# A change to a kernel

A Trainium2 kernel in raw Bass. Each change is traced through the code before it is run; then its result is given, and at the end why.

## The inputs

From the reference program:

~~~python
kernel_name = 'mk_adaln_d1_jaxref_r4_4acef3'
_drawn_inputs = setup_inputs
def setup_inputs(seed: int=0):
    np.random.seed(seed)
    _w = jnp.asarray
    def _L0_attn_setup():
        import jax, jax.numpy as jnp
        import numpy as np
        import math
        D_MODEL = 512
        NUM_HEADS = 16
        HEAD_DIM = D_MODEL // NUM_HEADS
        key = jax.random.key(seed)
        k_x, k_wqkv, k_bqkv, k_wo, k_bo = jax.random.split(key, 5)
        B, S = (2, 512)
        scale = 1.0 / math.sqrt(D_MODEL)
        return {'x': jax.random.normal(k_x, (B, S, D_MODEL), dtype=jnp.float32), 'w_qkv': jax.random.normal(k_wqkv, (3 * D_MODEL, D_MODEL), dtype=jnp.float32) * scale, 'b_qkv': jax.random.normal(k_bqkv, (3 * D_MODEL,), dtype=jnp.float32) * 0.01, 'w_out': jax.random.normal(k_wo, (D_MODEL, D_MODEL), dtype=jnp.float32) * scale, 'b_out': jax.random.normal(k_bo, (D_MODEL,), dtype=jnp.float32) * 0.01}
    _L0_attn_in = _L0_attn_setup()
    def _L0_ffn_setup():
        import jax, jax.numpy as jnp
        import numpy as np
        H = 512
        F = 352
        E = 64
        TOP_K = 6
        CAP = 128
        SCALE = 1.0
        F_SH = 2 * F
        B, S = (1, 512)
        key = jax.random.key(seed)
        ks = jax.random.split(key, 8)
        s = 0.02
        return {'hidden_states': jax.random.normal(ks[0], (B, S, H), jnp.float32), 'gate_w': jax.random.normal(ks[1], (E, H), jnp.float32) * s, 'w_gate': jax.random.normal(ks[2], (E, H, F), jnp.float32) * s, 'w_up': jax.random.normal(ks[3], (E, H, F), jnp.float32) * s, 'w_down': jax.random.normal(ks[4], (E, F, H), jnp.float32) * s, 'sh_gate': jax.random.normal(ks[5], (F_SH, H), jnp.float32) * s, 'sh_up': jax.random.normal(ks[6], (F_SH, H), jnp.float32) * s, 'sh_down': jax.random.normal(ks[7], (H, F_SH), jnp.float32) * s}
    _L0_ffn_in = _L0_ffn_setup()
    _L0_c = _w((lambda *s: np.random.randn(*s).astype(np.float32) * 0.05)(2, 512))
    _L0_wmod = _w((lambda *s: np.random.randn(*s).astype(np.float32) * 0.05)(512, 6 * 512) * 512 ** (-0.5))
    _d = {'L0_attn_x': _L0_attn_in['x'], 'L0_attn_w_qkv': _L0_attn_in['w_qkv'], 'L0_attn_b_qkv': _L0_attn_in['b_qkv'], 'L0_attn_w_out': _L0_attn_in['w_out'], 'L0_attn_b_out': _L0_attn_in['b_out'], 'L0_ffn_gate_w': _L0_ffn_in['gate_w'], 'L0_ffn_w_gate': _L0_ffn_in['w_gate'], 'L0_ffn_w_up': _L0_ffn_in['w_up'], 'L0_ffn_w_down': _L0_ffn_in['w_down'], 'L0_ffn_sh_gate': _L0_ffn_in['sh_gate'], 'L0_ffn_sh_up': _L0_ffn_in['sh_up'], 'L0_ffn_sh_down': _L0_ffn_in['sh_down'], 'L0_c': _L0_c, 'L0_wmod': _L0_wmod}
    _x0 = _d['L0_attn_x']
    _d['L0_attn_x'] = jax.random.normal(jax.random.fold_in(jax.random.key(seed), 1), (2, 1024, 512), dtype=_x0.dtype)
    del _x0
    return _d
def setup_inputs(seed=0):
    import zlib
    import numpy as np
    out = dict(_drawn_inputs(seed))
    spreads = {}
    factors = {'L0_attn_b_qkv': 8.0,
     'L0_attn_b_out': 8.0,
     'L0_ffn_gate_w': 8.0,
     'L0_ffn_w_gate': 8.0,
     'L0_ffn_w_up': 8.0,
     'L0_ffn_w_down': 8.0,
     'L0_ffn_sh_gate': 4.014,
     'L0_ffn_sh_up': 3.924,
     'L0_ffn_sh_down': 3.919}
    for name, (base, spread) in spreads.items():
        noise = np.random.default_rng([zlib.crc32(name.encode()), seed]).standard_normal(out[name].shape)
        drawn = base * np.exp(spread * noise) if base else spread * noise
        out[name] = jnp.asarray(drawn.astype(out[name].dtype))
    for name, factor in factors.items():
        out[name] = (out[name] * factor).astype(out[name].dtype)
    return out
~~~

## The kernel

This version passes the check below. Parts that the changes do not touch are left out, as marked.

~~~python
from contextlib import ExitStack
import concourse.bass as bass
from concourse import mybir
P = 128
F32 = mybir.dt.float32
F32R = mybir.dt.float32r
BF16 = mybir.dt.bfloat16
U32 = mybir.dt.uint32
ACT = mybir.ActivationFunctionType
ALU = mybir.AluOpType
AX_X = mybir.AxisListType.X
B, S, D = 2, 1024, 512
T = B * S
KD = D // P
NT = T // P
TB = S // P
# ... lines 17 to 19 left out
GT = 4
GN = GT * P
NGRP = T // GN
HB = S // GN
E, F, TOPK, CAP = 64, 352, 6, 128
# ... lines 25 to 30 left out
EPS = 1e-5
# ... lines 32 to 34 left out
SA, CA, GA, SB, CB, GB = range(6)
START, DSTART = 1, 16
UNROLL = 4
class Arena:
    def __init__(self, tensor, words):
        self.tensor, self.words, self.used = tensor, words, 0
    def carve(self, shape, dt=F32):
        words = 1
        for n in shape[1:]:
            words *= n
        if dt is BF16:
            words = (words + 1) // 2
        v = self.tensor[0:shape[0], self.used:self.used + words]
        self.used += words
        assert self.used <= self.words, (self.used, self.words)
        if dt is not F32:
            v = v.bitcast(dt)
        if len(shape) == 3:
            v = v.rearrange("p (a b) -> p a b", b=shape[2])
        elif len(shape) == 4:
            v = v.rearrange("p (a b c) -> p a b c", b=shape[2], c=shape[3])
        return v
def build(nc, x, wqkv, bqkv, wo, bo, gatew, wgu, wd, shgu, shd, c, wmod, out):
    x_rows = x.rearrange("(t p) d -> p t d", p=P)
    out_rows = out.rearrange("(t p) d -> p t d", p=P)
    h2_dram = nc.dram_tensor("h2_dram", [TD, D], F32, kind="Internal").ap()
    y_dram = nc.dram_tensor("y_dram", [TD, D], F32, kind="Internal").ap()
    oT_dram = nc.dram_tensor("oT_dram", [D, T], F32, kind="Internal").ap()
    slot_dram = nc.dram_tensor("slot_dram", [CAP * E, 2], F32, kind="Internal").ap()
    h2_rows = h2_dram.rearrange("(t p) d -> p t d", p=P)
    y_rows = y_dram.rearrange("(t p) d -> p t d", p=P)
    oT_cols = oT_dram.rearrange("(k p) t -> p k t", p=P)
    with ExitStack() as ctx:
        def sb(name, shape, dt=F32, scope=ctx):
            return scope.enter_context(nc.sbuf_tensor(name, shape, dt))
        def sem(name):
            return ctx.enter_context(nc.semaphore(name))
        def wait_alone(eng, what, value):
            eng.wait_ge(what, value)
            eng.nop(nofuse=True)
        psum = ctx.enter_context(nc.psum_tensor("psum", [P, 8, 512], F32))
        ident = sb("ident", [P, P])
        ident_bf = sb("ident_bf", [P, P], BF16)
# ... lines 78 to 85 stand in the diff
        iota_e = sb("iota_e", [P, E])
        tok_id = sb("tok_id", [P, GT])
        attention_scope = ctx.enter_context(ExitStack())
# ... lines 89 to 121 stand in the diff
        xn_ready = sem("xn_ready")
        h_mm = sem("h_mm")
        h_out = sem("h_out")
# ... lines 125 to 154 stand in the diff
                               allow_small_or_imprecise_dtypes=True).then_inc(const_g, 1)
                nc.gpsimd.iota(tok_id[:, :], [[P, GT]], base=0, channel_multiplier=1,
                               allow_small_or_imprecise_dtypes=True).then_inc(const_g, 1)
                nc.gpsimd.iota(empty[:, :, 0], [[0, E]], base=T, channel_multiplier=1,
                               allow_small_or_imprecise_dtypes=True).then_inc(const_g, 1)
                pool.wait_ge(const_v, 5)
                nc.gpsimd.affine_select(out=ident[:, :], in_=ident[:, :], compare_op=ALU.not_equal, fill=1.0,
                                        base=0, pattern=[[-1, P]], channel_multiplier=1).then_inc(const_g, 1)
                nc.gpsimd.affine_select(out=ident_bf[:, :], in_=ident_bf[:, :], compare_op=ALU.not_equal,
                                        fill=1.0, base=0, pattern=[[-1, P]], channel_multiplier=1)\
                    .then_inc(const_g, 1)
                nc.gpsimd.affine_select(out=mask_bf[:, :], in_=mask_bf[:, :], compare_op=ALU.is_ge, fill=MASKED,
# ... lines 167 to 290 stand in the diff
        ks = [sb(f"ks{b}", [P, HG, S], F32R, scope) for b in range(B)]
        words2 = 23552
        carve = Arena(sb("arena2", [P, words2], scope=scope), words2).carve
        wg = carve([P, KD * 3, P])
        part_hi = [carve([P, S]) for _ in range(2)]
        part_lo = [carve([P, S]) for _ in range(2)]
        vT = carve([P, S])
        v = [carve([P, TB, P]) for _ in range(B)]
        prob = carve([P, 4, S])
        pT = carve([P, 2, HG, TB * P])
        low = carve([P, 2, HG])
        den = carve([P, 2, HG])
        rden = carve([P, 2, HG])
        rden_T = carve([P, 2, P])
        bqs = carve([P, NG])
        oS = carve([P, B, S])
        wg_in = sem("wg_in")
        bqs_ready = sem("bqs_ready")
        t_ready = [sem("t_ready_act"), sem("t_ready_dve")]
        t_free = [sem("t_free_act"), sem("t_free_dve")]
        split_done = sem("split_done")
        parts_in = [sem("parts_in0"), sem("parts_in1")]
        s_ready = sem("s_ready")
# ... lines 314 to 323 left out
        units = [(i, h) for i in range(TB) for h in range(HG)]
# ... lines 325 to 330 left out
        for n, (i, h) in enumerate(units):
# ... lines 332 to 345 left out
        def pairs(step):
            def run(eng):
                with eng.Fori(0, NG - 1) as g:
                    for b in range(B):
                        step(g, b, False)
                for b in range(B):
                    step(NG - 1, b, b == B - 1)
# ... lines 353 to 359 left out
        def empty_proj(eng, mine, it, p, m, g, b):
# ... lines 361 to 363 left out
            half = slice(n * GN, (n + 1) * GN)
            def project(dst, part, scale, bias):
                bias = bias[:, g:g + 1] if isinstance(g, int) else bias[:, bass.ds(g, 1)]
                if mine == 0:
                    return nc.scalar.activation(dst, src, ACT.Identity, bias=bias, scale=scale)
                return nc.vector.tensor_scalar(dst, src, scale, bias, ALU.mult, ALU.add)
            if kind in ("q", "k"):
                part = "qk".index(kind)
                args = (part, (-SCALE, 1.0)[part], (bqs, bq[:, 1, :])[part])
                project(part_lo[part][:, half], *args)
                project(part_hi[part][:, half].bitcast(F32R), *args).then_inc(t_free[mine], 1)
            elif kind == "v":
# ... lines 376 to 380 left out
        def empty_unit(eng, mine, it, m, last):
# ... lines 382 to 387 left out
            if i >= 2:
                eng.wait_ge(pv_done, it * TB + i - 1)
# ... lines 390 to 393 left out
        def split(dve, it, p, m):
# ... lines 395 to 398 left out
            part = "qk".index(kind)
            half = slice(n * GN, (n + 1) * GN)
            dve.wait_ge(t_free[mine], START + use_no(it, m) + 1)
            nc.vector.tensor_tensor(part_lo[part][:, half], part_lo[part][:, half], part_hi[part][:, half],
                                    ALU.subtract).then_inc(split_done, 1)
        with nc.Block() as block:
            @block.sync
            def _(sp):
                def load_w(g):
                    sp.dma_start(wg, wqkv[g].rearrange("p (a c) -> p a c", c=P)).then_inc(wg_in, 16)
                def lay_parts(splits, b):
                    for part, buf, which in ((0, qs[b], (0, 0, 1, 1)), (1, ks[b], (0, 1, 0, 1))):
                        sp.wait_ge(split_done, splits + 2 * (part + 1))
                        for h in range(HG):
                            for row, lo in enumerate(which):
                                src = (part_lo if lo else part_hi)[part]
                                sp.dma_start(buf[row * HD:(row + 1) * HD, h, :].bitcast(F32),
                                             src[h * HD:(h + 1) * HD, :]).then_inc(parts_in[b], 16)
                def step(g, b, last):
                    it = g * B + b
                    if not last:
                        lay_parts(it * SPLITS + SPLITS, successor(g, b)[1])
                    if b == 0 and not isinstance(g, int):
                        m = of_proj[5]
                        sp.wait_ge(t_ready[m % 2], use_no(it, m) + 1)
                        load_w(g + 1)
                    sp.wait_ge(o_done, START + it * TB + TB)
                    sp.dma_start(oT_cols[:, g, b * S:(b + 1) * S] if isinstance(g, int) else
                                 oT_cols[:, bass.ds(g, 1), b * S:(b + 1) * S].rearrange("p a t -> p (a t)"),
                                 oS[:, b, :]).then_inc(o_stored[b], 16)
                for b in range(B):
# ... lines 430 to 438 stand in the diff
                    kind, n = PROJ[p]
                    if p == 0:
                        pe.wait_ge(wg_in, n_w * 16)
                    pe.wait_ge(t_free[m % 2], START + use_no(it, m))
                    if kind == "vt":
                        mv = (4 + n) if it is None else of_proj[4 + n]
                        pe.wait_ge(t_free[mv % 2], START + use_no(it, mv) + 1)
                        for j in range(4):
                            last = nc.tensor.transpose(psum[:, BANKS[m % 2], j * P:(j + 1) * P],
                                                       vT[:, (n * 4 + j) * P:(n * 4 + j + 1) * P], ident[:, :])
                    else:
                        part = "qkv".index(kind)
                        for k in range(KD):
                            last = nc.tensor.matmul(psum[:, BANKS[m % 2], :], wg[:, k * 3 + part, :],
                                                    hT[:, k, b * S + n * GN:b * S + (n + 1) * GN],
                                                    start=(k == 0), stop=(k == KD - 1))
                    last.then_inc(t_ready[m % 2], 1)
                def scores(it, b, n):
                    i, h = units[n]
                    if n >= 2:
                        pe.wait_ge(probs, it * NU + n - 1)
                    s = s_bank(n)
# ... lines 461 to 467 left out
                def turn(it, n, last_it):
                    i, h = units[n]
                    pe.wait_ge(probs, it * NU + n + 1)
                    for m in of_unit[n]:
                        j0 = uses[m][2]
                        mu = unit_use(m, last_it)
                        pe.wait_ge(t_free[mu % 2], START + use_no(it, mu))
                        for j in range(j0, min(i + 1, j0 + 4)):
                            last = nc.tensor.transpose(psum[:, BANKS[mu % 2], (j - j0) * P:(j - j0 + 1) * P],
                                                       prob[:, n % 4, j * P:(j + 1) * P], ident[:, :])
                        last.then_inc(t_ready[mu % 2], 1)
                def values(it, b, i, last_it):
                    mu = unit_use(of_unit[4 * i + 3][-1], last_it)
                    for m in (mu - 1, mu):
                        pe.wait_ge(t_free[m % 2], START + use_no(it, m) + 1)
                    if i == 0:
                        pe.wait_ge(o_done, START + it * TB)
                    elif i >= 2:
                        pe.wait_ge(o_done, START + it * TB + i - 1)
                    bank = O_BANKS[i % 2]
                    for j in range(i + 1):
                        for h in range(HG):
                            last = nc.tensor.matmul(psum[h * HD:(h + 1) * HD, bank, 0:P],
                                                    v[b][:, j, h * HD:(h + 1) * HD], pT[:, i % 2, h, j * P:(j + 1) * P],
                                                    start=(j == 0), stop=(j == i))
                    last.then_inc(pv_done, 1)
                    pe.wait_ge(rden_ready, START + it * TB + i + 1)
                    for h in range(HG):
                        last = nc.tensor.matmul(psum[h * HD:(h + 1) * HD, bank, P:2 * P],
                                                rden[:, i % 2, h:h + 1].broadcast_to([P, HD]), ident[:, :],
                                                start=True, stop=True)
                    last.then_inc(rb_done, 1)
                def step(g, b, last):
                    it = g * B + b
                    g2, b2 = successor(g, b)
                    for n in range(NU):
# ... lines 504 to 508 left out
                        if n % HG == 0 and n:
                            values(it, b, n // HG - 1, last)
# ... lines 511 to 514 left out
                    values(it, b, TB - 1, last)
# ... lines 516 to 522 left out
            def _(act):
                act.sem_inc(t_free[0], START)
                act.wait_ge(bqs_ready, 1)
                def exps(it, n):
# ... lines 527 to 529 left out
                    if h == 0 and not (isinstance(it, int) and i < 2):
                        act.wait_ge(rden_ready, START + it * TB + i - 1)
                    nc.scalar.activation(prob[:, n % 4, 0:w], s_bank(n)[:, 0:w], ACT.Exp,
                                         bias=low[:, i % 2, h:h + 1], scale=-1.0,
                                         accum_out=den[:, i % 2, h:h + 1]).then_inc(probs, 1)
                def step(g, b, last):
                    it = g * B + b
# ... lines 537 to 557 left out
            def _(dve):
                dve.sem_inc(t_free[1], START)
                dve.sem_inc(o_done, START)
                dve.sem_inc(rden_ready, START)
                nc.vector.tensor_scalar(bqs, bq[:, 0, :], -SCALE, None, ALU.mult).then_inc(bqs_ready, 1)
# ... lines 563 to 568 left out
                def combine(it, i, b, g):
                    dve.wait_ge(rb_done, it * TB + i + 1)
# ... lines 571 to 574 left out
                    dve.wait_ge(rb_copied, it * TB + i + 1)
                    nc.vector.tensor_tensor(oS[:, b, i * P:(i + 1) * P], psum[:, O_BANKS[i % 2], 0:P],
                                            rden_T[:, i % 2, :], ALU.mult).then_inc(o_done, 1)
                def step(g, b, last):
                    it = g * B + b
                    g2, b2 = successor(g, b)
                    for n in range(NU):
# ... lines 582 to 590 left out
                        if n % HG == HG - 1:
                            i = n // HG
                            dve.wait_ge(probs, it * NU + n + 1)
                            nc.vector.reciprocal(rden[:, i % 2, :], den[:, i % 2, :]).then_inc(rden_ready, 1)
# ... lines 595 to 599 left out
                    combine(it, TB - 1, b, g)
# ... lines 601 to 609 left out
        xs = sb("xs", [P, NT, D])
        hT = sb("late_a", [P, KD, T])
        oT = sb("late_b", [P, KD, T])
        arena = sb("arena", [P, 20 * 1024])
        used = [0]
        def carve(shape, dt=F32, at=None):
            n = 1
            for s in shape[1:]:
                n *= s
            words = n if dt is not BF16 else (n + 1) // 2
            start = used[0] if at is None else at
            if at is None:
                used[0] += words
                assert used[0] <= 20 * 1024, used[0]
            v = arena[0:shape[0], start:start + words]
            if dt is not F32:
                v = v.bitcast(dt)
            if len(shape) == 3:
                v = v.rearrange("p (a b) -> p a b", b=shape[2])
            elif len(shape) == 4:
                v = v.rearrange("p (a b c) -> p a b c", b=shape[2], c=shape[3])
            return v
        woT = carve([P, KD, D])
        gw = carve([P, KD, E])
        sgu = carve([P, KD * (2 * SC - 1), P])
        sd = carve([P, SC, D])
        yT = carve([P, KD, GN])
        h2 = yT.rearrange("p k (t x) -> p (k t x)", x=P).rearrange("p (t d) -> p t d", d=D)
        h2T = carve([P, KD, GN])
        guS = carve([P, SC, GN])
        silu = hT[:, 0, 0:2 * GN].rearrange("p (a b) -> p a b", b=GN)
        x_mod = hT[:, 1, 0:2 * D].rearrange("p (a b) -> p a b", b=D)
        scr = hT[:, 2, :]
        hot = scr[:, 0:GT * TOPK * E].rearrange("p (t k e) -> p t k e", k=TOPK, e=E)
        scr2 = hT[:, 3, :]
        hot_pos = scr2[:, 0:GT * TOPK * E].rearrange("p (t k e) -> p t k e", k=TOPK, e=E)
        c3 = [0]
        base3 = hT[:, 1, 2 * D:T]
        def c3arve(shape, dt=F32):
# ... lines 649 to 654 left out
            assert c3[0] <= T - 2 * D
# ... lines 656 to 667 left out
        boga = c3arve([P, KD, B])
# ... lines 669 to 673 left out
        top = sb("top", [P, GT, 8])
        top_i = sb("top_i", [P, GT, 8], U32)
        top_f = c3arve([P, GT, 8])
        picked = sb("picked", [P, GT, E], BF16)
        carry = sb("carry", [P, E])
        carry_bf = sb("carry_bf", [P, E], BF16)
        gsum = sb("gsum", [P, E])
        pos_k = sb("pos_k", [P, GT, TOPK])
        over = sb("over", [P, GT, TOPK])
        dest = sb("dest", [P, GT, TOPK])
        dest_u = sb("dest_u", [P, GT, TOPK], U32)
        entry = sb("entry", [P, GT, TOPK, 2])
# ... lines 686 to 716 left out
        with nc.Block() as block:
            @block.sync
            def _(sp):
                sp.sem_inc(h2_out, DSTART)
                sp.dma_start(woT, wo).then_inc(wo_in, 16)
                sp.dma_start(oT[:, :, 0:GN], oT_cols[:, :, 0:GN]).then_inc(oT_in, 16)
                sp.dma_start(xs[:, 0:GT, :], x_rows[:, 0:GT, :]).then_inc(x3_in, 16)
# ... lines 724 to 728 left out
                sp.dma_start(oT[:, :, GN:T], oT_cols[:, :, GN:T]).then_inc(oT_in, 16)
                sp.dma_start(xs[:, GT:NT, :], x_rows[:, GT:NT, :]).then_inc(x3_in, 16)
                with sp.Fori(0, NGRP) as it:
                    sp.wait_ge(h2_ready, it * GT + GT)
                    sp.dma_start(h2_rows[:, bass.ds(it * GT, GT), :], h2).then_inc(h2_out, 16)
                sp.wait_ge(h2_out, DSTART + 16 * NGRP)
            @block.gpsimd
            def _(pool):
                with pool.Fori(0, NGRP) as it:
                    wait_alone(pool, dest_ready, it + 1)
                    for t in range(GT):
                        for k in range(TOPK):
                            pool.indirect_dma_start(
                                out=slot_dram, out_offset=bass.IndirectOffsetOnAxis(ap=dest_u[:, t, k:k + 1], axis=0),
                                in_=entry[:, t, k, :], in_offset=None, bounds_check=CAP * E - 1,
                                oob_is_err=False).then_inc(scattered, 16)
                pool.wait_ge(scattered, DSTART + NGRP * GT * TOPK * 16)
            @block.tensor
            def _(pe):
                pe.wait_ge(wo_in, 16)
                pe.wait_ge(oT_in, 32)
                with pe.Fori(0, NGRP) as it:
                    pe.wait_ge(sd_done, START + it * GT)
                    for j in range(KD):
                        for k in range(KD):
                            last = nc.tensor.matmul(psum[:, j, :], woT[:, k, j * P:(j + 1) * P],
                                                    oT[:, k, bass.ds(it * GN, GN)], start=(k == 0), stop=(k == KD - 1))
# ... lines 756 to 802 left out
                    for t in range(GT):
                        if t >= 2:
                            pe.wait_ge(sd_done, START + it * GT + t - 1)
# ... lines 806 to 811 left out
            def _(act):
                act.wait_ge(bg_ready, 1)
                with act.Fori(0, B) as b:
                    with act.Fori(0, HB) as m:
                        it = b * HB + m
                        act.wait_ge(h2_out, DSTART + it * 16)
                        for j in (0, 2):
                            act.wait_ge(y_mm, it * KD + j + 1)
                            nc.scalar.activation(yT[:, j, :], psum[:, j, :], ACT.Identity,
                                                 bias=boga[:, j, bass.ds(b, 1)],
                                                 scale=modT[:, GA, j, bass.ds(b, 1)]).then_inc(y_act, 1)
                        act.wait_ge(l2_var, it + 1)
                        nc.scalar.activation(std3, var3, ACT.Sqrt).then_inc(l2_std, 1)
# ... lines 825 to 837 left out
            def _(dve):
                dve.sem_inc(sd_done, START)
                for b in range(B):
                    i_ = nc.vector.tensor_tensor(boga[:, :, b], boT[:, :], modT[:, GA, :, b], ALU.mult)
# ... lines 842 to 845 left out
                with dve.Fori(0, B) as b:
                    with dve.Fori(0, HB) as m:
                        it = b * HB + m
                        dve.wait_ge(h2_out, DSTART + it * 16)
                        for j in (1, 3):
                            dve.wait_ge(y_mm, it * KD + j + 1)
                            nc.vector.tensor_scalar(yT[:, j, :], psum[:, j, :], modT[:, GA, j, bass.ds(b, 1)],
                                                    boga[:, j, bass.ds(b, 1)], ALU.mult, ALU.add).then_inc(y_dve, 1)
                        N2 = 3 * GT + 1
                        for t in range(GT):
                            xt = xs[:, bass.ds(it * GT + t, 1), :].rearrange("p a d -> p (a d)")
                            dve.wait_ge(yt_mm, it * GT + t + 1)
                            nc.vector.tensor_tensor(xt, xt, psum[:, 4 + t, :], ALU.add).then_inc(x1_done, 1)
                            wait_alone(dve, x1_done, it * GT + t + 1)
                            nc.vector.bn_stats(stats3[:, t, :], xt).then_inc(l2_v, 1)
# ... lines 861 to 864 left out
                        nc.vector.tensor_scalar(var3, mv3[:, :, 1], EPS, None, ALU.add).then_inc(l2_var, 1)
                        dve.wait_ge(l2_std, it + 1)
                        nc.vector.reciprocal(rstd3, std3).then_inc(l2_v, 1)
                        dve.wait_ge(l2_v, it * N2 + 2 * GT + 1)
                        for t in range(GT):
# ... lines 870 to 872 left out
                            nc.vector.scalar_tensor_tensor(out=x_mod[:, t % 2, :], in0=xt, scalar=mv3[:, t, 0:1], in1=r1,
                                                           op0=ALU.subtract, op1=ALU.mult).then_inc(l2_v, 1)
                            dve.wait_ge(l2_v, it * N2 + 2 * GT + 2 + t)
                            nc.vector.scalar_tensor_tensor(out=h2[:, t, :], in0=x_mod[:, t % 2, :],
                                                           scalar=rstd3[:, t:t + 1], in1=r2,
                                                           op0=ALU.mult, op1=ALU.add).then_inc(h2_ready, 1)
# ... lines 879 to 890 left out
                        nc.vector.tensor_tensor(lsub, lg,
                                                lmax.rearrange("p (t o) -> p t o", o=1).broadcast_to([P, GT, E]),
                                                ALU.subtract).then_inc(r_sub, 1)
# ... lines 894 to 899 left out
                        wait_alone(dve, scattered, DSTART + it * GT * TOPK * 16)
                        for t in range(GT):
                            i_ = nc.vector.max(top[:, t, :], lexp[:, t, :])
                        then(i_)
                        for t in range(GT):
                            i_ = nc.vector.max_index(top_i[:, t, :], top[:, t, :], lexp[:, t, :])
                        then(i_)
                        then(nc.vector.tensor_copy(top_f, top_i[:, :, :]))
                        for t in range(GT):
                            i_ = nc.vector.tensor_tensor(
# ... lines 910 to 913 left out
                        with nc.allow_low_precision(reason="zeros and ones, exact in bfloat16"):
                            for t in range(GT):
                                i_ = nc.vector.tensor_reduce(picked[:, t, :], hot[:, t].rearrange("p k e -> p e k"),
                                                             AX_X, ALU.add)
                        i_.then_inc(pick_ready, 1)
# ... lines 919 to 924 left out
                        for t in range(GT):
                            i_ = nc.vector.tensor_tensor(
# ... lines 927 to 930 left out
                        for t in range(GT):
                            i_ = nc.vector.tensor_reduce(pos_k[:, t, :], hot_pos[:, t], AX_X, ALU.add)
# ... lines 933 to 946 left out
                        for _ in range(NR - step[0]):
                            dve.sem_inc(r_v, 1)
# ... lines 949 to 954 left out
                        for t in range(GT):
# ... lines 956 to 961 left out
                            nc.vector.tensor_tensor(xt, xt, x_mod[:, t % 2, :], ALU.add).then_inc(sd_done, 1)
# ... lines 963 to 1011 left out
        with nc.Block() as block:
            @block.sync
            def _(sp):
                sp.dma_start(slots, slot_dram.rearrange("(p e) w -> p e w", e=E)).then_inc(slots_in, 16)
# ... lines 1016 to 1025 left out
            def _(pool):
                def gather(e, i, u):
# ... lines 1028 to 1031 left out
                    nc.gpsimd.tensor_copy(get_idx[u][:, :], slot_tok[:, bass.ds(e, 1)]).then_inc(get_ready, 1)
# ... lines 1033 to 1039 left out
                def step(i, u):
                    e = i * UNROLL + u
                    nc.gpsimd.tensor_copy(add_idx[u][:, :], slot_tok[:, bass.ds(e, 1)]).then_inc(add_ready, 1)
                    pool.wait_ge(add_ready, e + 1)
                    wait_alone(pool, d_out, e + 1)
                    wait_alone(pool, added, DSTART + e * 16)
                    pool.indirect_dma_start(
                        out=y_dram, out_offset=bass.IndirectOffsetOnAxis(ap=add_idx[u][:, 0:1], axis=0),
                        in_=dsc[u], in_offset=None, compute_op=ALU.add,
                        bounds_check=TD - 1, oob_is_err=True).then_inc(added, 16)
# ... lines 1050 to 1054 left out
                pool.wait_ge(added, DSTART + E * 16)
            @block.tensor
            def _(pe):
# ... lines 1058 to 1108 left out
            def _(act):
                def weigh(e, u):
# ... lines 1111 to 1113 left out
                    wait_for(act, added, DSTART + (e - UNROLL + 1) * 16 if not isinstance(e, int) or e >= UNROLL
# ... lines 1115 to 1127 left out
            def _(dve):
# ... lines 1129 to 1143 left out
                def step(i, u):
# ... lines 1145 to 1150 left out
                    nc.vector.tensor_tensor(gu[u % 2], sil[u % 2], psum[:, 3, 0:F], ALU.mult).then_inc(gu_out, 1)
# ... lines 1152 to 1162 left out
        with nc.Block() as block:
            @block.sync
            def _(sp):
                for n in range(NGRP):
                    if n >= 2:
                        sp.wait_ge(f_done, n - 1)
                    sp.dma_start(yt[n % 2], y_rows[:, n * GT:(n + 1) * GT, :]).then_inc(y_in[n % 2], 16)
            @block.scalar
            def _(act):
# ... lines 1172 to 1177 left out
            def _(dve):
                for n in range(NGRP):
                    dve.wait_ge(y_in[n % 2], 16 * (n // 2 + 1))
                    for t in range(GT):
                        i_ = nc.vector.tensor_tensor(yt[n % 2][:, t, :], yt[n % 2][:, t, :],
                                                     rowsB[:, 2, n // HB, :], ALU.mult)
                    i_.then_inc(f_tmp, 1)
                    dve.wait_ge(f_tmp, n + 1)
                    nc.vector.tensor_tensor(xs[:, n * GT:(n + 1) * GT, :], xs[:, n * GT:(n + 1) * GT, :], yt[n % 2],
                                            ALU.add).then_inc(f_done, 1)
# ... lines 1188 to 1225 left out
~~~

## The check

Each version is built for the chip and then run in the instruction-level simulator with its race detector on. The run must end, and the outputs must be finite and agree with the reference within bounds. A version can fail by a data race, a semaphore race, a deadlock, NaN or inf, wrong values, a read of memory that it has not written, or a refusal by the build. The simulator fills memory that was never written with NaN and refuses most reads of bytes that still belong to an earlier tile.

## Change 1, to the kernel above

~~~diff
--- before.py
+++ after.py
@@ -78,8 +78,9 @@
         mask_bf = sb("mask_bf", [P, P], BF16)
         before_bf = sb("before_bf", [P, P], BF16)
         ones_bf = sb("ones_bf", [P, P], BF16)
-        ones = sb("ones", [P, P])
-        modT = sb("modT", [P, 6, KD, B])
+        zeros = sb("zeros", [P, D])
+        empty = sb("empty", [P, E, 2])
+        modT = sb("modT", [P, 3, KD, B])
         rowsB = sb("rowsB", [P, 3, B, D])
         bq = sb("bq", [P, 3, NG])
         boT = sb("boT", [P, KD])
@@ -89,33 +90,37 @@
         hT = sb("hT", [P, KD, T], scope=attention_scope)
         scope = ExitStack()
         xs = sb("xs1", [P, NT, D], scope=scope)
-        words1 = 16 * 1024
+        words1 = 24 * 1024
         carve = Arena(sb("arena1", [P, words1], scope=scope), words1).carve
         cT = carve([P, KD, B])
         cs = carve([P, KD, B])
-        wm = [carve([P, KD, D]) for _ in range(2)]
-        xn = carve([P, 2, GT * D]).rearrange("p n (t d) -> p n t d", d=D)
-        stats = carve([P, TB, 6])
-        mv = carve([P, TB, 2])
-        var = carve([P, TB])
-        std = carve([P, TB])
-        rstd = carve([P, TB])
-        clamp = carve([P, KD, B])
-        diag = [carve([P, P]) for _ in range(2)]
-        zeros = carve([P, D])
-        empty = carve([P, E, 2])
+        HALF = P // B
+        cs_wide = carve([P, KD, P])
+        WM_BUFS = 4
+        wm = [carve([P, KD, D]) for _ in range(WM_BUFS)]
+        mod_row = carve([P, 6, D])
+        size = carve([P, D])
+        twice_pos = carve([P, D])
+        xn = carve([P, NT, D])
+        stats = carve([P, NT, 6])
+        mv = carve([P, NT, 2])
+        var = carve([P, NT])
+        std = carve([P, NT])
+        rstd = carve([P, NT])
+        c_in = sem("c_in")
         small_in = sem("small_in")
-        x_in = sem("x_in")
-        wm_in = [sem(f"wm_in{i}") for i in range(2)]
+        x_in = [sem(f"x_in{n}") for n in range(B)]
+        wm_in = [sem(f"wm_in{n}") for n in range(WM_BUFS)]
         const_v = sem("const_v")
         const_g = sem("const_g")
         c_silu = sem("c_silu")
+        wide_ready = sem("wide_ready")
         mod_mm = sem("mod_mm")
         mod_out = sem("mod_out")
         mod_fix = sem("mod_fix")
-        diag_ready = sem("diag_ready")
-        row_mm = sem("row_mm")
-        row_out = sem("row_out")
+        modT_mm = sem("modT_mm")
+        modT_out = sem("modT_out")
+        rows_out = sem("rows_out")
         ln_v = sem("ln_v")
         ln_var = sem("ln_var")
         ln_std = sem("ln_std")
@@ -125,30 +130,42 @@
         init_out = sem("init_out")
         scattered = sem("scattered")
         added = sem("added")
-        ROW_SRC = (CB, SB, GB)
+        MODS = (SA, CA, GA, CB, SB, GB)
+        COLS = (SA, CA, GA)
+        ROWS = (CB, SB, GB)
+        FIXES = {}
+        for m in MODS:
+            FIXES[m] = max(FIXES.values(), default=0) + {CA: 1, CB: 1, GA: 4, GB: 4}.get(m, 0)
+        H_BANKS = 6
+        N_INIT = NT + 1
         with nc.Block() as block:
             @block.sync
             def _(sp):
-                sp.dma_start(cT, c).then_inc(small_in, 16)
+                sp.dma_start(cT, c).then_inc(c_in, 16)
+                def load_mod(n):
+                    if n >= WM_BUFS:
+                        sp.wait_ge(mod_mm, n - WM_BUFS + 1)
+                    sp.dma_start(wm[n % WM_BUFS], wmod[MODS[n]]).then_inc(wm_in[n % WM_BUFS], 16)
+                for b in range(B):
+                    sp.dma_start(xs[:, b * TB:(b + 1) * TB, :], x_rows[:, b * TB:(b + 1) * TB, :])\
+                        .then_inc(x_in[b], 16)
+                    load_mod(2 * b)
+                    load_mod(2 * b + 1)
                 sp.dma_start(bq[:, :, :], bqkv).then_inc(small_in, 16)
                 sp.dma_start(boT[:, :], bo).then_inc(small_in, 16)
-                for w in range(6):
-                    if w >= 2:
-                        sp.wait_ge(mod_mm, w - 1)
-                    sp.dma_start(wm[w % 2], wmod[w]).then_inc(wm_in[w % 2], 16)
-                    if w < NT // GT:
-                        if w:
-                            sp.wait_ge(x_in, 16 * w)
-                        sp.dma_start(xs[:, w * GT:(w + 1) * GT, :], x_rows[:, w * GT:(w + 1) * GT, :])\
-                            .then_inc(x_in, 16)
-                sp.wait_ge(const_v, 5)
-                sp.wait_ge(const_g, 7)
-                n_init = 0
-                for t in range(NT):
-                    sp.dma_start(y_rows[:, t, :], zeros).then_inc(init_out, 16)
-                    n_init += 1
-                sp.dma_start(slot_dram.rearrange("(p e) w -> p e w", e=E), empty).then_inc(init_out, 16)
-                sp.wait_ge(init_out, 16 * (n_init + 1))
+                load_mod(4)
+                load_mod(5)
+                n_rows = 0
+                for r, m in enumerate(ROWS):
+                    sp.wait_ge(mod_out, MODS.index(m) + 1)
+                    sp.wait_ge(mod_fix, FIXES[m])
+                    for b in range(B):
+                        for part in range(B):
+                            sp.dma_start(rowsB[part * HALF:(part + 1) * HALF, r, b, :],
+                                         mod_row[b * HALF:(b + 1) * HALF, m, :]).then_inc(rows_out, 16)
+                            n_rows += 1
+                sp.wait_ge(small_in, 32)
+                sp.wait_ge(rows_out, 16 * n_rows)
             @block.gpsimd
             def _(pool):
                 nc.gpsimd.iota(iota_e[:, :], [[1, E]], base=0, channel_multiplier=0,
@@ -167,124 +184,134 @@
                                         base=0, pattern=[[-1, P]], channel_multiplier=1).then_inc(const_g, 1)
                 nc.gpsimd.affine_select(out=before_bf[:, :], in_=ones_bf[:, :], compare_op=ALU.is_gt, fill=0.0,
                                         base=0, pattern=[[1, P]], channel_multiplier=-1).then_inc(const_g, 1)
-                pool.dma_start(h2_rows[:, NT, :], zeros).then_inc(scattered, 16)
-                pool.dma_start(y_rows[:, NT, :], zeros).then_inc(added, 16)
+                pool.dma_start(h2_rows[:, NT, :], zeros[:, :]).then_inc(scattered, 16)
+                pool.dma_start(y_rows[:, NT, :], zeros[:, :]).then_inc(added, 16)
                 pool.wait_ge(scattered, 16)
                 pool.wait_ge(added, 16)
             @block.tensor
             def _(pe):
-                pe.sem_inc(h_mm, START)
-                pe.wait_ge(c_silu, 1)
-                for w in range(6):
-                    pe.wait_ge(wm_in[w % 2], 16 * (w // 2 + 1))
-                    if w >= 2:
-                        pe.wait_ge(mod_out, w - 1)
-                    for j in range(KD):
-                        for k in range(KD):
-                            last = nc.tensor.matmul(psum[:, 7 * (w % 2), j * B:(j + 1) * B],
-                                                    wm[w % 2][:, k, j * P:(j + 1) * P], cs[:, k, :],
-                                                    start=(k == 0), stop=(k == KD - 1))
+                def vector(n):
+                    pe.wait_ge(wm_in[n % WM_BUFS], 16 * (n // WM_BUFS + 1))
+                    if n:
+                        pe.wait_ge(mod_out, n)
+                    for k in range(KD):
+                        last = nc.tensor.matmul(psum[:, 6, :], cs_wide[:, k, :], wm[n % WM_BUFS][:, k, :],
+                                                start=(k == 0), stop=(k == KD - 1))
                     last.then_inc(mod_mm, 1)
-                pe.wait_ge(const_v, 5)
-                for n in range(3 * B):
+                def turn_vector(n):
+                    m = MODS[n]
+                    pe.wait_ge(mod_out, n + 1)
+                    if FIXES[m]:
+                        pe.wait_ge(mod_fix, FIXES[m])
+                    if n:
+                        pe.wait_ge(modT_out, n)
                     for k in range(KD):
-                        pe.wait_ge(diag_ready, n * KD + k + 1)
-                        last = nc.tensor.matmul(psum[:, 1 + n, k * P:(k + 1) * P], ones[:, :],
-                                                diag[(n * KD + k) % 2], start=True, stop=True)
-                        last.then_inc(row_mm, 1)
+                        last = nc.tensor.transpose(psum[:, 7, k * P:(k + 1) * P], mod_row[:, m, k * P:(k + 1) * P],
+                                                   ident[:, :])
+                    last.then_inc(modT_mm, 1)
+                def turn_x(g):
+                    pe.wait_ge(xn_ready, (g + 1) * GT)
+                    for k in range(KD):
+                        q = g * KD + k
+                        if q >= H_BANKS:
+                            pe.wait_ge(h_out, q - H_BANKS + 1)
+                        for t in range(GT):
+                            last = nc.tensor.transpose(psum[:, q % H_BANKS, t * P:(t + 1) * P],
+                                                       xn[:, g * GT + t, k * P:(k + 1) * P], ident[:, :])
+                        last.then_inc(h_mm, 1)
+                pe.wait_ge(wide_ready, 1)
                 pe.wait_ge(const_g, 7)
-                pe.wait_ge(row_out, 3 * B)
-                with pe.Fori(0, B) as b:
-                    for n in range(2):
-                        pe.wait_ge(h_out, START + b * 2 * KD)
-                        for t in range(GT):
-                            pe.wait_ge(xn_ready, b * TB + n * GT + t + 1)
-                            for k in range(KD):
-                                last = nc.tensor.transpose(psum[:, n * KD + k, t * P:(t + 1) * P],
-                                                           xn[:, n, t, k * P:(k + 1) * P], ident[:, :])
-                        last.then_inc(h_mm, 1)
+                vector(0)
+                vector(1)
+                turn_vector(0)
+                turn_vector(1)
+                turn_x(0)
+                turn_x(1)
+                vector(2)
+                turn_x(2)
+                turn_x(3)
+                turn_vector(2)
+                for n in range(3, 6):
+                    vector(n)
             @block.scalar
             def _(act):
-                act.sem_inc(h_out, START)
-                act.wait_ge(small_in, 48)
+                act.wait_ge(c_in, 16)
                 nc.scalar.activation(cs, cT, ACT.Silu).then_inc(c_silu, 1)
-                with act.Fori(0, B) as b:
+                for b in range(B):
                     act.wait_ge(ln_var, b + 1)
-                    nc.scalar.activation(std, var, ACT.Sqrt).then_inc(ln_std, 1)
-                    act.wait_ge(mod_fix, 5)
-                    for n in range(2):
-                        act.wait_ge(h_mm, START + b * 2 + n + 1)
+                    nc.scalar.activation(std[:, b * TB:(b + 1) * TB], var[:, b * TB:(b + 1) * TB], ACT.Sqrt)\
+                        .then_inc(ln_std, 1)
+                    act.wait_ge(modT_out, 2)
+                    for g in range(b * HB, (b + 1) * HB):
                         for k in range(KD):
-                            nc.scalar.activation(hT[:, k, bass.ds(b * S + n * GN, GN)], psum[:, n * KD + k, :],
-                                                 ACT.Identity, bias=modT[:, SA, k, bass.ds(b, 1)],
-                                                 scale=modT[:, CA, k, bass.ds(b, 1)]).then_inc(h_out, 1)
+                            q = g * KD + k
+                            act.wait_ge(h_mm, q + 1)
+                            nc.scalar.activation(hT[:, k, g * GN:(g + 1) * GN], psum[:, q % H_BANKS, :],
+                                                 ACT.Identity, bias=modT[:, SA, k, b:b + 1],
+                                                 scale=modT[:, CA, k, b:b + 1]).then_inc(h_out, 1)
             @block.vector
             def _(dve):
                 nc.vector.memset(ident[:, :], 0.0).then_inc(const_v, 1)
                 nc.vector.memset(ident_bf[:, :], 0.0).then_inc(const_v, 1)
                 nc.vector.memset(mask_bf[:, :], 0.0).then_inc(const_v, 1)
                 nc.vector.memset(ones_bf[:, :], 1.0).then_inc(const_v, 1)
-                nc.vector.memset(zeros, 0.0)
                 nc.vector.memset(empty[:, :, 1], 0.0)
-                nc.vector.memset(ones[:, :], 1.0).then_inc(const_v, 1)
-                for w in range(6):
-                    dve.wait_ge(mod_mm, w + 1)
-                    nc.vector.tensor_copy(modT[:, w, :, :].rearrange("p k b -> p (k b)"),
-                                          psum[:, 7 * (w % 2), 0:KD * B]).then_inc(mod_out, 1)
-                dve.wait_ge(mod_out, 6)
-                fixed = 0
-                for w in (CA, CB):
-                    nc.vector.tensor_scalar(modT[:, w, :, :], modT[:, w, :, :], 1.0, None, ALU.add)\
-                        .then_inc(mod_fix, 1)
-                    fixed += 1
-                for w in (GA, GB):
-                    nc.vector.tensor_scalar(clamp, modT[:, w, :, :], -0.25, None, ALU.min).then_inc(mod_fix, 1)
-                    nc.vector.tensor_scalar(cT, modT[:, w, :, :], 0.0, None, ALU.is_ge).then_inc(mod_fix, 1)
-                    nc.vector.tensor_scalar(modT[:, w, :, :], modT[:, w, :, :], 0.25, None, ALU.max)\
-                        .then_inc(mod_fix, 1)
-                    fixed += 3
-                    dve.wait_ge(mod_fix, fixed)
-                    nc.vector.tensor_tensor(modT[:, w, :, :], modT[:, w, :, :], clamp, ALU.subtract)\
-                        .then_inc(mod_fix, 1)
-                    fixed += 1
-                    dve.wait_ge(mod_fix, fixed)
-                    nc.vector.tensor_tensor(modT[:, w, :, :], modT[:, w, :, :], cT, ALU.mult).then_inc(mod_fix, 1)
-                    fixed += 1
-                    dve.wait_ge(mod_fix, fixed)
-                    nc.vector.tensor_tensor(modT[:, w, :, :], modT[:, w, :, :], clamp, ALU.add)\
-                        .then_inc(mod_fix, 1)
-                    fixed += 1
-                    dve.wait_ge(mod_fix, fixed)
-                dve.wait_ge(const_g, 4)
-                for n in range(3 * B):
-                    r, b = divmod(n, B)
-                    for k in range(KD):
-                        m = n * KD + k
-                        if m >= 2:
-                            dve.wait_ge(row_mm, m - 1)
-                        nc.vector.tensor_scalar(diag[m % 2], ident[:, :], modT[:, ROW_SRC[r], k, b:b + 1], None,
-                                                ALU.mult).then_inc(diag_ready, 1)
-                for n in range(3 * B):
-                    dve.wait_ge(row_mm, (n + 1) * KD)
-                    nc.vector.tensor_copy(rowsB[:, n // B, n % B, :], psum[:, 1 + n, :]).then_inc(row_out, 1)
-                with dve.Fori(0, B) as b:
-                    dve.wait_ge(x_in, b * 32 + 32)
-                    for t in range(TB):
-                        nc.vector.bn_stats(stats[:, t, :], xs[:, b * TB + t, :]).then_inc(ln_v, 1)
-                    wait_alone(dve, ln_v, b * 17 + 8)
-                    for t in range(TB):
+                nc.vector.memset(zeros[:, :], 0.0).then_inc(const_v, 1)
+                dve.wait_ge(c_silu, 1)
+                for b in range(B):
+                    i_ = nc.vector.tensor_copy(cs_wide[:, :, b * HALF:(b + 1) * HALF],
+                                               cs[:, :, b:b + 1].broadcast_to([P, KD, HALF]))
+                i_.then_inc(wide_ready, 1)
+                def norm(b, done):
+                    tiles = range(b * TB, (b + 1) * TB)
+                    row = slice(b * TB, (b + 1) * TB)
+                    dve.wait_ge(x_in[b], 16)
+                    for t in tiles:
+                        nc.vector.bn_stats(stats[:, t, :], xs[:, t, :]).then_inc(ln_v, 1)
+                    dve.wait_ge(ln_v, done + TB)
+                    for t in tiles:
                         nc.vector.bn_aggr(mv[:, t, :], stats[:, t, :]).then_inc(ln_v, 1)
-                    dve.wait_ge(ln_v, b * 17 + 16)
-                    nc.vector.tensor_scalar(var, mv[:, :, 1], EPS, None, ALU.add).then_inc(ln_var, 1)
+                    dve.wait_ge(ln_v, done + 2 * TB)
+                    nc.vector.tensor_scalar(var[:, row], mv[:, row, 1], EPS, None, ALU.add).then_inc(ln_var, 1)
                     dve.wait_ge(ln_std, b + 1)
-                    nc.vector.reciprocal(rstd, std).then_inc(ln_v, 1)
-                    dve.wait_ge(ln_v, b * 17 + 17)
-                    for t in range(TB):
-                        n = t // GT
-                        if t % GT == 0:
-                            dve.wait_ge(h_mm, START + b * 2)
-                        nc.vector.tensor_scalar(xn[:, n, t % GT, :], xs[:, b * TB + t, :], mv[:, t, 0:1],
-                                                rstd[:, t:t + 1], ALU.subtract, ALU.mult).then_inc(xn_ready, 1)
+                    nc.vector.reciprocal(rstd[:, row], std[:, row]).then_inc(ln_v, 1)
+                    dve.wait_ge(ln_v, done + 2 * TB + 1)
+                    for t in tiles:
+                        nc.vector.tensor_scalar(xn[:, t, :], xs[:, t, :], mv[:, t, 0:1], rstd[:, t:t + 1],
+                                                ALU.subtract, ALU.mult).then_inc(xn_ready, 1)
+                    return done + 2 * TB + 1
+                def vector(n):
+                    m = MODS[n]
+                    row = mod_row[:, m, :]
+                    dve.wait_ge(mod_mm, n + 1)
+                    nc.vector.tensor_copy(row, psum[:, 6, :]).then_inc(mod_out, 1)
+                    dve.wait_ge(mod_out, n + 1)
+                    if m in (CA, CB):
+                        nc.vector.tensor_scalar(row, row, 1.0, None, ALU.add).then_inc(mod_fix, 1)
+                    elif m in (GA, GB):
+                        nc.vector.scalar_tensor_tensor(out=size, in0=row, scalar=-1.0, in1=row,
+                                                       op0=ALU.mult, op1=ALU.max).then_inc(mod_fix, 1)
+                        dve.wait_ge(mod_fix, FIXES[m] - 3)
+                        nc.vector.tensor_scalar(size, size, 0.25, None, ALU.max).then_inc(mod_fix, 1)
+                        nc.vector.tensor_scalar(twice_pos, row, 0.0, 2.0, ALU.is_ge, ALU.mult).then_inc(mod_fix, 1)
+                        dve.wait_ge(mod_fix, FIXES[m] - 1)
+                        nc.vector.scalar_tensor_tensor(out=row, in0=twice_pos, scalar=1.0, in1=size,
+                                                       op0=ALU.subtract, op1=ALU.mult).then_inc(mod_fix, 1)
+                def keep_turned(n):
+                    dve.wait_ge(modT_mm, n + 1)
+                    nc.vector.tensor_copy(modT[:, MODS[n], :, :],
+                                          psum[:, 7, :].rearrange("p (k b x) -> p k b x", b=B, x=HALF)[:, :, :, 0])\
+                        .then_inc(modT_out, 1)
+                done = norm(0, 0)
+                vector(0)
+                vector(1)
+                keep_turned(0)
+                keep_turned(1)
+                norm(1, done)
+                vector(2)
+                keep_turned(2)
+                for n in range(3, 6):
+                    vector(n)
         scope.close()
         scope = ExitStack()
         qs = [sb(f"qs{b}", [P, HG, S], F32R, scope) for b in range(B)]
@@ -430,9 +457,13 @@
                     sp.sem_inc(o_stored[b], DSTART)
                 load_w(0)
                 lay_parts(0, 0)
+                for t in range(NT):
+                    sp.dma_start(y_rows[:, t, :], zeros[:, :]).then_inc(init_out, 16)
+                sp.dma_start(slot_dram.rearrange("(p e) w -> p e w", e=E), empty[:, :, :]).then_inc(init_out, 16)
                 pairs(step)(sp)
                 for b in range(B):
                     sp.wait_ge(o_stored[b], DSTART + 16 * NG)
+                sp.wait_ge(init_out, 16 * N_INIT)
             @block.tensor
             def _(pe):
                 def project(it, p, m, g, b, n_w):
~~~

### Trace

1. The diff, hunk by hunk.
 - Constants: `ones` goes, `zeros` [P,512] and `empty` [P,64,2] move to lasting tensors, and `modT` shrinks from 6 to 3 vectors.
 - Arena 1: 24*1024 words; new `cs_wide`, four `wm`, `mod_row`, `size`, `twice_pos`, full `xn`; new semaphores `c_in`, `x_in[2]`, `wm_in[4]`, `wide_ready`, `modT_mm`, `modT_out`, `rows_out`.
 - Sync: new load order, and rows are copied by DMA into `rowsB`.
 - Pool: `zeros[:, :]` slices only.
 - Tensor, scalar and vector: unrolled; bank 6 for vectors, bank 7 for turned vectors, banks 0 to 5 for x.
 - Attention block: `y_dram` and `slot_dram` initialisation, 17 DMAs on `init_out`.

2. Does arena 1 fit? Words: cT 8, cs 8, cs_wide 512, wm 8192, mod_row 3072, size 512, twice_pos 512, xn 8192, stats 96, mv 32, three vectors 48. The sum is 21184, below 24576.

3. Does SBUF hold the attention scope with the larger constants? hT 32768, qs 32768, ks 32768, arena2 23552*4 = 94208: 192512 bytes. Constants: ident 512, four bf16 tiles 1024, zeros 2048, empty 512, modT 96, rowsB 12288, bq 48, boT 16, iota_e 256, tok_id 16: 16816. The total is 209328. The Trainium skill's SBUF page gives about 208 KiB usable, so about 3,500 bytes remain before small padding. In the first scope hT, xs1 and the 96 KiB arena make 160 KiB plus constants. Growth in the later scopes is 1952 bytes; the last phases' allocations are left out.

4. Does the new matmul compute the same vector? `cs_wide` columns 0-63 hold batch 0 and 64-127 batch 1, by two copies over `HALF` = 64; `wide_ready` sits on the second, and PE waits for it. `cs` is guarded by `c_silu`, and cT by `c_in` 16. With lhsT = `cs_wide[:, k, :]` and rhs = `wm[:, k, :]`, the output is [128, 512] fp32, exactly one bank, and partition b*64+x holds batch b. The contraction is over k and partitions as before.

5. Do the fix counts match? `MODS` is SA, CA, GA, CB, SB, GB. The running maximum gives 0, 1, 5, 6, 6, 10. GA starts at 1: size=|row| gives 2, and the wait is 5-3 = 2. The max with 0.25 gives 3, `twice_pos` 4, and the wait is 4; the final write gives 5. GB starts at 6, waits 7, then 9, and ends at 10. Each read of a freshly written tile follows a wait that covers its writer. The value is (2*[g>=0]-1)*max(|g|,0.25), the same as the old clamp formula, g = 0 included (+0.25).

6. Could GB's write of `size` land on GA's last read? Vectors 3 and 4 lie between them on the same FIFO engine, and DVE waits on `mod_out` 4, whose increment comes from a later DVE instruction than GA's last. That closes it.

7. Bank 6: `vector(n)` on PE waits `mod_out` n, the copy-out of vector n-1. DVE reads after `mod_mm` n+1. Bank 7: `turn_vector(n)` waits `modT_out` n, and DVE reads after `modT_mm` n+1. Neither overlaps a foreign access, and x uses `q % 6`, banks 0 to 5.

8. Is the turned layout right? Transpose k puts d on partitions and (b x) in columns k*128 on. The view (k b x) at x = 0 gives [P, 4, 2], matching `modT[:, MODS[n], :, :]`; the indices are 0, 1, 2, within the new size. `turn_vector(1)` waits `mod_fix` 1, so CA carries its +1; `turn_vector(2)` waits 5. `mod_out` n+1 covers SA.

9. x banks. q = 6 waits `h_out` 1, q = 15 waits `h_out` 10, while ACT's evacuation of q = 9 is the tenth increment. ACT waits `h_mm` q+1. `xn_ready` (g+1)*4 covers group g; g = 3 waits 16. ACT reads modT SA and CA after `modT_out` 2; the later GA write is to other bytes. hT columns g*512 on match b = g // 2.

10. Norm counts: norm(0) waits 8, 16, 17; norm(1) with done = 17 waits 25, 33, 34. The increments are 8+8+1 each. `wait_alone` became `wait_ge` before `bn_aggr`. Is the wait lost? The value is now a Python constant and the same DVE queue holds the wait directly in front, so the order stands.

11. Is there a cycle? DVE: norm(0), vectors 0 and 1, kept 0 and 1, norm(1), vector 2, kept 2, vectors 3 to 5. PE: vectors 0, 1, turned 0, 1, x 0, 1, vector 2, x 2, 3, turned 2, vectors 3 to 5. norm(1) needs `ln_std` 2, for which ACT first evacuates q = 0..7; PE supplies those from norm(0) alone. PE issues vector 2 before x 2, which needs norm(1); DVE reaches vector 2 after norm(1). `turned 2` needs DVE vector 2, whose matmul was already issued. SP's `load_mod(4)` waits `mod_mm` 1 and `load_mod(5)` waits 2, both early. No cycle appears.

12. wm slots: load 4 refills slot 0 after `mod_mm` 1, and PE then waits `wm_in[0]` 32; load 5 does the same with slot 1. The two DMAs on one semaphore cannot be in flight together, since `mod_mm` 1 implies the first landed.

13. Rows: `CB` waits `mod_out` 4 and `mod_fix` 6; `SB` 5 and 6; `GB` 6 and 10. Each (r, b) gets both partition halves from the half of batch b, 12 DMAs, and SP waits 192. So all 128 partitions of `rowsB` are written, in the old CB, SB, GB order.

14. Removed waits. PE's `const_v` is implied by `const_g` 7: ident's select waits `const_v` 5, and Pool's seven increments are three iotas and four selects. `small_in` is now 32 for bq and boT, waited by SP before the block ends and before attention's read of `bq`. Pool's zeros DMAs stand behind `const_v` 5, the zeros memset. `empty` column 1 is memset just before zeros on the same FIFO engine.

15. Moved initialisation: 16 y tiles plus slots is 17 DMAs, `N_INIT` = 17, waited in the attention block, before any routing scatter or expert accumulate. Their sources lie outside both arenas, so arena2 cannot overwrite them. The old h_mm/h_out `START` increments go together with their waits in this phase; any use on left-out lines cannot be judged.

16. Weighing: no fault is found. The tightest points are SBUF in attention, closed by about 3,500 spare bytes, and `mod_row` read by DMA after in-place fixes, closed by `sp.wait_ge(mod_fix, FIXES[m])`. The forecast is a pass.

Verdict before the run: it passes the check (chance of passing: 88 in 100).

### Result

The version passed the check.

## Why change 1 passed

A near version failed with a semaphore race:

~~~text
SemaphoreRace: SP (I-59) increments semaphore 100:small_in from 16 to 32 and is not ordered after Activation (I-244)'s wait for it >= 16, which can be met by SP (I-52) (incremented it to 16) and also by this update: on hardware the wait may pass after either.
~~~

From that version to this one:

~~~diff
--- before.py
+++ after.py
@@ -108,4 +108,5 @@
         std = carve([P, NT])
         rstd = carve([P, NT])
+        c_in = sem("c_in")
         small_in = sem("small_in")
         x_in = [sem(f"x_in{n}") for n in range(B)]
@@ -141,5 +142,5 @@
             @block.sync
             def _(sp):
-                sp.dma_start(cT, c).then_inc(small_in, 16)
+                sp.dma_start(cT, c).then_inc(c_in, 16)
                 def load_mod(n):
                     if n >= WM_BUFS:
@@ -164,5 +165,5 @@
                                          mod_row[b * HALF:(b + 1) * HALF, m, :]).then_inc(rows_out, 16)
                             n_rows += 1
-                sp.wait_ge(small_in, 48)
+                sp.wait_ge(small_in, 32)
                 sp.wait_ge(rows_out, 16 * n_rows)
             @block.gpsimd
@@ -235,5 +236,5 @@
             @block.scalar
             def _(act):
-                act.wait_ge(small_in, 16)
+                act.wait_ge(c_in, 16)
                 nc.scalar.activation(cs, cT, ACT.Silu).then_inc(c_silu, 1)
                 for b in range(B):
~~~

The easiest place to break was the early start of the SiLU. The kernel before the change counted `cT`, `bq` and `boT` on `small_in`, and the scalar engine waited for the full 48, so no subset could satisfy it. This version wants `cT` alone.

The near version waited `act.wait_ge(small_in, 16)` while `bq` and `boT` still raised the same semaphore. Its message names SP (I-52) and SP (I-59), likely the `cT` and `bq` loads. Nothing SP waits on lies between them: `load_mod(0)` to `load_mod(3)` have `n < WM_BUFS`, so their guard is skipped and the loads can be in flight together.

Here `sp.dma_start(cT, c).then_inc(c_in, 16)` is the only increment of `c_in`, so `act.wait_ge(c_in, 16)` means that `cT` has landed. `small_in` keeps two loads, and its one wait is for 32, their sum.

The deciding rule is in the message: a wait must not be satisfiable by an update that is ordered neither after it nor after the updates that it counts. The Trainium skill's DMA page gives the chip's reason: engines finish independently, so two DMAs sharing a semaphore can fill a count before the first has landed. In the near version the SiLU could then read stale `cT`; a chip was not run.

The trace in hindsight. The forecast was right. Step 4 has the deciding fact, "cT by c_in 16", and step 14 has the matching total of 32 for `bq` and `boT`. Neither asks why 16 would be unsafe on a shared `small_in`. Step 12 applies that reasoning only to `wm_in`, so the closest risk was closed by a correct line without its reason.

The recount gives 21184 arena words, 209328 bytes in attention, 12 row DMAs and 17 initialisation DMAs.

The pass settles, for the build and the simulator, the space doubt in step 3, including the later phases left out there, and the left-out uses of `h_mm` and `h_out` in step 15.

To carry over. When a change makes one consumer wait for only the first of several DMAs in flight on a shared semaphore, check that no other DMA can satisfy that lower count; a wait for the full sum does not have this problem.
